# A change to a kernel

A Trainium2 kernel in raw Bass. Each change is traced through the code before it is run; then its result is given, and at the end why.

## The inputs

From the reference program:

~~~python
kernel_name = 'mk_flamingo_gated_d1_seqx_r2_0bf9e9'
~~~

The reference program's inputs, by name, type and shape:

~~~text
x: float32 [16, 256, 1024]
ctx_512: float32 [16, 256, 256]
g_xattn: float32 [1]
g_ffn: float32 [1]
L0_ffn_w_cls: float32 [64, 1024]
L0_ffn_bias: float32 [64]
L0_ffn_w_gate_up: float32 [32, 1024, 1024]
L0_ffn_w_down: float32 [32, 512, 1024]
~~~

## The kernel

This version passes the check below. Parts that the changes do not touch are left out, as marked.

~~~python
from contextlib import ExitStack
import concourse.bass as bass
from concourse import mybir
F32 = mybir.dt.float32
F16 = mybir.dt.float16
I32 = mybir.dt.int32
U32 = mybir.dt.uint32
ALU = mybir.AluOpType
ACT = mybir.ActivationFunctionType
AXX = mybir.AxisListType.X
P = 128
D = 32
G = 4
KV = 8
NH = G * KV
S = 256
T2 = S // P
H = NH * D
KB = H // P
NROUTED = 32
NALL = 64
TOPK = 8
CAP = 512
CT = CAP // P
FF = 512
FB = FF // P
# ... lines 27 to 29 left out
XS_SCALE = 64.0
C_SCALE = 16.0
W_SCALE = 256.0
A_SCALE = 32.0
M_SCALE = 32768.0
P_LOG = 12
# ... lines 36 to 42 stand in the diff
    def add(self, instruction):
        instruction.then_inc(self.sem, 1)
        self.n += 1
        return self.base + self.n
    def wait(self, value=None):
# ... lines 48 to 50 left out
def gated_block_kernel(nc, x, ctx_512, g_xattn, g_ffn, w_cls, bias, w_gate_up, w_down, out, nb=16, ne=NROUTED):
    ntok = nb * S
# ... lines 53 to 56 left out
    gu_v = w_gate_up.rearrange("e (k p) (h f) -> e p k h f", p=P, h=2)
    dn_v = w_down.rearrange("e (k p) h -> e p k h", p=P)
    pairs = nc.dram_tensor("pairs", [ntok, 2 * H], F16).ap()
    lists = nc.dram_tensor("lists", [NROUTED * CAP, 2], I32).ap()
    pairs_v = pairs.rearrange("(b t p) h -> b p t h", p=P, t=T2)
    lists_v = lists.rearrange("(e c p) w -> e p c w", p=P, c=CT)
    lists_all = lists.rearrange("(p a) w -> p (a w)", p=P)
    with ExitStack() as whole:
        stack = [whole]
        def sb(name, shape, dt=F32):
            return stack[-1].enter_context(nc.sbuf_tensor(name, shape, dt))
        def sem(name):
            return whole.enter_context(nc.semaphore(name))
        psum = whole.enter_context(nc.psum_tensor("psum", [P, 8, 512], F32))
        ident = sb("ident", [P, P], F16)
        spare = sb("spare", [P, 4])
        filled = sb("filled", [1, NROUTED], I32)
# ... lines 74 to 92 stand in the diff
        xs = sb("xs", [P, T2, 2, H], F16)
        xt = sb("xt", [P, 2, T2, KB, P], F16)
        wc = sb("wc", [P, KB, 2, NALL], F16)
        stats = sb("stats", [P, 2, T2, 2, 6])
# ... lines 97 to 102 left out
        recip = sb("recip", [P, T2, G])
# ... lines 104 to 108 left out
        tri = sb("tri", [P, P], F16)
        ones = sb("ones", [P, P], F16)
# ... lines 111 to 122 left out
        topi = sb("topi", [P, T2, TOPK], U32)
        topf = sb("topf", [P, T2, TOPK])
        left = sb("left", [P, T2, NALL])
        mask = sb("mask", [P, T2, NALL], F16)
# ... lines 127 to 138 left out
        dest = sb("dest", [P, T2 * TOPK], I32)
        entry = sb("entry", [P, T2 * TOPK, 2], I32)
        wcraw = at[0:NALL, 0].rearrange("p h d -> p (h d)")
        wcpair = phi[0:NALL, 0:2, :]
# ... lines 143 to 152 stand in the diff
        apair = sb("apair", [P, 2, FB, CAP], F16)
        ys = sb("ys", [P, CT, H])
        ps_s = psum[:, 0:2, :]
        ps_t = psum[:, 2:6, :].rearrange("p (r b) n -> p r (b n)", r=2)
        ps_v = psum[:, 6, 0:T2 * G * 33].rearrange("p (t g d) -> p t g d", t=T2, g=G)
        ps_x = psum[:, 7, :]
        ps_x16 = psum[:, 7, :].bitcast(F16)
        ps_gu = psum[:, 0:4, :].rearrange("p (r h) n -> p r h n", r=2)
        ps_y = psum[:, 4:6, :]
        ps_g16 = [psum[:, 6, :].bitcast(F16), psum[:, 7, :].bitcast(F16)]
        small_in = sem("small_in")
        x1_in, cx_in, xr_in = sem("x1_in"), sem("cx_in"), sem("xr_in")
# ... lines 165 to 172 stand in the diff
        dve_order = sem("dve_order")
        pool_order = sem("pool_order")
        setup_dve = sem("setup_dve")
        setup_act = sem("setup_act")
# ... lines 177 to 190 left out
        t_full, t_free = sem("t_full"), sem("t_free")
# ... lines 192 to 201 left out
        wpair_hi, wpair_lo = sem("wpair_hi"), sem("wpair_lo")
        gt_full, gt_free = sem("gt_full"), sem("gt_free")
        gu_full = sem("gu_full")
        sg_ready, a32_ready = sem("sg_ready"), sem("a32_ready")
        ahi_ready, alo_ready = sem("ahi_ready"), sem("alo_ready")
        y_full, y_free = sem("y_full"), sem("y_free")
        def on(b, lag):
            return not isinstance(b, int) or 0 <= b + lag < nb
        def at_step(b, n):
            return isinstance(b, int) and b == n
        def fills_of(step):
            lag = {"K": 1, "Q": 1, "M": 1, "X": -2, "L": -2, "C": -2}
            return [f for f in FILLS if on(step, {"M1": 0, "X0": -1}.get(f, lag[f[0]]))]
        def nth_fill(step, name):
            if isinstance(step, int):
                return sum(len(fills_of(i)) for i in range(-2, step)) + fills_of(step).index(name) + 1
            return nth_fill(2, name) + len(FILLS) * (step - 2)
# ... lines 219 to 224 left out
        def nth_norm1(b):
            return 2 * b - 2 + (max(0, 3 - b) if isinstance(b, int) else 0)
        def nth_norm2(b):
            return 2 * b + 5 - (max(0, b + 4 - nb) if isinstance(b, int) else 0)
        def loops(eng, step):
            for b in range(-2, 3):
                step(b, b % 2)
            with eng.Fori(0, (nb - 6) // 2) as i:
                step(2 * i + 3, 1)
                step(2 * i + 4, 0)
            for b in range(nb - 3, nb + 3):
                step(b, b % 2)
        def is_first(b):
# ... lines 238 to 247 stand in the diff
            sp.dma_start(gates[:, 0:1], g_xattn.rearrange("(a b) -> a b", a=1).to_broadcast([P, 1])).then_inc(small_in, 16)
            sp.dma_start(gates[:, 1:2], g_ffn.rearrange("(a b) -> a b", a=1).to_broadcast([P, 1])).then_inc(small_in, 16)
            sp.dma_start(bias_b[:], bias.rearrange("(a b) -> a b", a=1).to_broadcast([P, NALL])).then_inc(small_in, 16)
            sp.dma_start(wcraw, w_cls).then_inc(small_in, 16)
            sp.wait_ge(consts, 1)
            sp.dma_start(lists_all, empty[:].rearrange("p a w -> p (a w)")).then_inc(lists_set, 16)
            def load_a(b):
                if not is_first(b):
                    sp.wait_ge(qlo_ready, 2 * b)
                    sp.wait_ge(kd_ready, b)
                sp.dma_start(x1[:], x_v[b]).then_inc(x1_in, 16)
                sp.dma_start(cx[:], c_v[b].rearrange("p t (k d) -> p t k d", d=D)).then_inc(cx_in, 16)
            def maxima_rows(b, par, hf):
                sp.wait_ge(x_free, fill_m(b, hf))
                hs = hf * NH // 2
                for part in range(2):
                    sp.dma_start(qs[96 + part:97 + part, par, hs:hs + NH // 2, :],
                                 mrow[16 * part:16 * part + 16, hf, :]).then_inc(mrow_in[hf], 16)
            def load_r(b):
                if not is_first(b):
                    sp.wait_ge(x2_ready, b)
                sp.dma_start(xr[:], x_v[b]).then_inc(xr_in, 16)
            def store_x2(b):
                sp.wait_ge(x2_ready, b + 1)
                sp.dma_start(o_v[b], x2[:]).then_inc(x2_out, 16)
            def store_pairs(b):
                sp.wait_ge(xs_ready, b + 1)
                sp.dma_start(pairs_v[b], xs[:].rearrange("p t a h -> p t (a h)")).then_inc(pairs_out, 16)
            def step(b, par):
                if on(b, 2):
                    load_a(b + 2)
                if on(b, 0):
                    maxima_rows(b, par, 1)
                if on(b, -1):
                    store_x2(b - 1)
                if on(b, 0):
                    load_r(b)
                if on(b, 1):
                    maxima_rows(b + 1, 1 - par, 0)
                if on(b, -1):
# ... lines 288 to 308 stand in the diff
                sp.dma_start(slots[:, par], lists_v[e]).then_inc(slots_in[par], 16)
            loops(sp, step)
            sp.wait_ge(lists_out, 16 * T2 * TOPK * nb)
# ... lines 312 to 325 stand in the diff
        @block.gpsimd
        def _(pool):
            def const(ins):
                ins.then_inc(pool_order, 1)
# ... lines 330 to 332 left out
            const(pool.iota(empty[:], pattern=[[0, NROUTED * CT], [0, 2]], base=int(NO_SLOT), channel_multiplier=0))
            pool.memset(ident[:], 0.0).then_inc(consts, 1)
            pool.wait_ge(consts, 1)
            const(pool.affine_select(out=ident[:], in_=ident[:], compare_op=ALU.not_equal, fill=1.0, base=0,
# ... lines 337 to 351 left out
            const(pool.memset(ks[96:98, :, :, :], M_SCALE))
# ... lines 353 to 355 left out
            def carry_wait(n):
                pool.wait_ge(pool_order, n0 + n)
                pool.tensor_tensor(spare[:, 2:3], spare[:, 3:4], spare[:, 3:4], ALU.mult).then_inc(pool_order, 1)
# ... lines 359 to 370 left out
            def low_probs(b, kv):
                for tt in range(2):
                    if tt == 0 and kv % 2 == 0:
                        continue
                    u = 2 * kv + tt
                    pool.wait_ge(phi_dve if tt == 0 else phi_act, 8 * b + kv + 1)
                    if not (is_first(b) and kv < 4):
                        pool.wait_ge(v_full, 8 * b + kv - 3)
                    pool.tensor_tensor(plo[:, u % 8], prob[:, u % 4], phi[:, u % 8], ALU.subtract).then_inc(plo_pool, 1)
            def scatter(b, n0, n1):
                if n0 == 0:
                    if is_first(b):
                        pool.wait_ge(lists_set, 16)
                    pool.wait_ge(entry_ready, b + 1)
                    carry_wait(b)
                for n in range(n0, min(n1, T2 * TOPK)):
                    pool.indirect_dma_start(
                        out=lists, out_offset=bass.IndirectOffsetOnAxis(ap=dest[:, n:n + 1].bitcast(U32), axis=0),
                        in_=entry[:, n, :], in_offset=None, bounds_check=NROUTED * CAP - 1,
                        oob_is_err=False).then_inc(lists_out, 16)
            def step(b, par):
                for kv in range(KV):
                    if on(b, 0):
                        low_probs(b, kv)
                    if kv == 0 and on(b, 2):
                        norm1(b + 2)
                    if kv == 3 and on(b, -1):
                        norm2(b - 1)
                    if kv in (2, 4) and on(b, 2):
                        low_q(b + 2, par, kv // 4)
                    if on(b, -3):
                        scatter(b - 3, 3 * kv, 3 * kv + 3)
            loops(pool, step)
            pool.wait_ge(lists_out, 16 * T2 * TOPK * nb)
            pool.memset(slots[:], 0).then_inc(stage1, 1)
            pool.wait_ge(stage1, 4)
            pool.wait_ge(pairs_out, 16 * nb)
            pool.wait_ge(x2_out, 16 * nb)
            pool.memset(xg[:], 0.0).then_inc(pool_order, 1)
# ... lines 410 to 439 stand in the diff
        def _(act):
            act.wait_ge(small_in, 64)
            act.activation(tgate[:], gates[:], ACT.Tanh).then_inc(setup_act, 1)
            act.activation(wcpair[:, 0, :], wcraw, ACT.Copy, scale=W_SCALE).then_inc(setup_act, 1)
            act.wait_ge(consts, 2)
            def hi_q(b, par, t):
                if t == 0:
                    act.wait_ge(nmr_ready, nth_norm1(b))
                    if not (isinstance(b, int) and b < 2):
                        act.wait_ge(x_full, of_p(b - 2, "Q7"))
                for c in range(2):
                    act.activation(qd[:, par, t, :, c, :], x1[:, t].rearrange("p (h d) -> p h d", d=D), ACT.Identity,
                                   scale=rstd[:, 0, t:t + 1], bias=nmr[:, 0, t:t + 1]).then_inc(qhi_ready, 1)
            def hi_k(b):
                act.wait_ge(cx_in, 16 * (b + 1))
                if not is_first(b):
                    act.wait_ge(x_full, of_p(b - 1, "K1"))
                    act.wait_ge(vd_ready, b)
                for c in (0, 2):
                    act.activation(kd[:, :, :, c * D:(c + 1) * D], cx[:], ACT.Copy, scale=C_SCALE).then_inc(khi_ready, 1)
            def hi_x(b):
                act.wait_ge(nmr_ready, nth_norm2(b))
                if not is_first(b):
                    act.wait_ge(x_full, of_r(b - 1, "X3"))
                    act.wait_ge(pairs_out, 16 * b)
                for t in range(T2):
                    act.activation(xs[:, t, 0, :], x2[:, t], ACT.Identity, scale=rstd[:, 1, t:t + 1],
                                   bias=nmr[:, 1, t:t + 1]).then_inc(xhi_ready, 1)
            def k_stack(b, par, u):
                act.wait_ge(x_full, of_p(b, f"K{u}"))
                act.activation(ks[0:96, par, 4 * u:4 * u + 4, :].rearrange("p k s -> p (k s)"), ps_x16[0:96, :],
                               ACT.Copy).then_inc(x_free, 1)
            def q_stack(b, par, kv):
                act.wait_ge(x_full, of_p(b, f"Q{kv}"))
                act.activation(qs[0:96, par, G * kv:G * kv + G, :].rearrange("p k s -> p (k s)"), ps_x16[0:96, :],
                               ACT.Copy).then_inc(x_free, 1)
            def m_rows(b, hf):
                act.wait_ge(x_full, fill_m(b, hf))
                if not is_first(b):
                    act.wait_ge(mrow_in[hf], 32 * b)
                act.activation(mrow[:, hf, :], ps_x16[0:32, 0:S], ACT.Copy).then_inc(x_free, 1)
            def x_stack(b, u):
                act.wait_ge(x_full, of_r(b, f"X{u}"))
                act.activation(xt[:, u % 2, u // 2].rearrange("p k s -> p (k s)"), ps_x16[:, :],
                               ACT.Copy).then_inc(x_free, 1)
            def router_exp(b):
                act.wait_ge(lneg_ready, b + 1)
                for t in range(T2):
                    act.activation(lexp[:, t], lg[:, t], ACT.Exp, bias=lneg[:, t:t + 1],
                                   scale=1.0 / (XS_SCALE * W_SCALE)).then_inc(lexp_ready, 1)
# ... lines 490 to 493 left out
            def exps(b, kv):
                for tt in range(2):
                    u = 2 * kv + tt
                    act.wait_ge(t_full, 16 * b + u + 1)
                    if not (is_first(b) and kv < 2):
                        act.wait_ge(*(low_done(b, kv - 2, tt) if kv >= 2 else low_done(b - 1, kv + KV - 2, tt)))
                    act.activation(prob[:, u % 4], ps_t[:, tt], ACT.Exp, bias=pbias[:],
                                   scale=1.0 / (XS_SCALE * C_SCALE * float(D) ** 0.5)).then_inc(t_free, 1)
            def high_probs(b, kv):
                u = 2 * kv + 1
                act.wait_ge(t_free, 16 * b + u + 1)
                if not (is_first(b) and kv < 4):
# ... lines 506 to 522 stand in the diff
                        k_stack(b + 1, 1 - par, kv // 3)
                    if on(b, 0):
                        exps(b, kv)
                    if on(b, 1):
                        q_stack(b + 1, 1 - par, kv)
                    if on(b, 0):
                        high_probs(b, kv)
                    if kv == 1 and on(b, 0):
                        m_rows(b, 1)
                    if kv < 3 and on(b, -2):
                        x_stack(b - 2, kv + 1)
                    if kv in (1, 2) and on(b, 2):
                        hi_q(b + 2, par, kv - 1)
                    if kv == 4 and on(b, -2):
                        router_exp(b - 2)
                    if kv == 4 and on(b, -1):
                        hi_x(b - 1)
                    if kv == 4 and on(b, 2):
                        hi_k(b + 2)
                    if kv == 5 and on(b, 1):
# ... lines 543 to 549 stand in the diff
            act.activation(tgate[:, 0:1], pbias[:], ACT.Copy).then_inc(stage1, 1)
            act.wait_ge(stage1, 4)
            def silu(e, j):
                n = FB * e + j
                act.wait_ge(gu_full, 2 * n + 1)
                if not (isinstance(n, int) and n < 2):
                    act.wait_ge(a32_ready, n - 1)
                act.activation(sg[:, j % 2], ps_gu[:, j % 2, 0], ACT.Silu, scale=1.0 / (XS_SCALE * W_SCALE)).then_inc(sg_ready, 1)
            def act_hi(e, j):
                n = FB * e + j
                act.wait_ge(a32_ready, n + 1)
                if not is_first(e) and j == 0:
                    act.wait_ge(y_full, 8 * e)
                act.activation(apair[:, 0, j], a32[:, j % 2], ACT.Copy).then_inc(ahi_ready, 1)
            def y_out(e, par, m):
                n, c = m // CT, m % CT
                act.wait_ge(y_full, 8 * e + m + 1)
                if not is_first(e) and n == 0 and c == 0:
                    act.wait_ge(added, 16 * CT * e)
                act.activation(ys[:, c, n * 512:(n + 1) * 512], ps_y[:, m % 2], ACT.Copy,
                               scale=slots[:, par, c, 1:2].bitcast(F32)).then_inc(y_free, 1)
# ... lines 571 to 586 stand in the diff
            setup = Tally(dve, dve_order)
            def link(ins, tally):
                tally.add(ins)
                tally.wait()
            dve.wait_ge(setup_act, 2)
            dve.tensor_scalar(tg_at[:], tgate[:, 0:1], 1.0 / C_SCALE, None, ALU.mult).then_inc(setup_dve, 1)
            dve.tensor_scalar(tg_ff[:], tgate[:, 1:2], ROUTE_SCALE / (A_SCALE * W_SCALE), None, ALU.mult).then_inc(setup_dve, 1)
            dve.scalar_tensor_tensor(out=wcpair[:, 1, :], in0=wcraw, scalar=W_SCALE, in1=wcpair[:, 0, :],
                                     op0=ALU.mult, op1=ALU.subtract).then_inc(setup_dve, 1)
            for u in range(2):
                dve.wait_ge(wc_t, u + 1)
                dve.tensor_copy(wc[:, :, u, :], ps_x16[:, 0:KB * NALL].rearrange("p (k e) -> p k e", k=KB)).then_inc(setup_dve, 1)
            dve.wait_ge(consts, 2)
            dve.wait_ge(setup_dve, 5)
            def carry_wait(tally):
                tally.add(dve.memset(spare[:, 0:1], 0.0))
            def norm_stats(src, which, tally):
# ... lines 604 to 607 left out
                carry_wait(tally)
# ... lines 609 to 611 left out
                scale = XS_SCALE ** -2
                dve.tensor_scalar(veps[:, which], mv[:, which, :, 1], scale, LN_EPS * scale, ALU.mult, ALU.add).then_inc(var_ready, 1)
# ... lines 614 to 625 left out
            def stats_q(b, tally):
                dve.wait_ge(x1_in, 16 * (b + 1))
                norm_stats(x1, 0, tally)
            def apply_q(b, tally):
                if not is_first(b):
                    dve.wait_ge(qlo_ready, 2 * b)
                norm_shift(0, nth_norm1(b))
                norm_apply(x1, 0, nth_norm1(b), tally)
# ... lines 634 to 639 left out
            def keep_k(b, par):
                dve.wait_ge(kd_ready, b + 1)
                if not (isinstance(b, int) and b < 2):
                    dve.wait_ge(v_full, 8 * (b - 1))
                dve.tensor_copy(vd[:, par].rearrange("p t k d -> p (t k d)"), kd[:].rearrange("p t k d -> p (t k d)")).then_inc(vd_ready, 1)
            def maxima(b, kv, t):
                for pr in range(2):
                    n = 32 * b + 4 * kv + 2 * t + pr
                    dve.wait_ge(s_full, n + 1)
                    if kv % 4 == 0 and t == 0 and pr == 0 and not is_first(b):
                        dve.wait_ge(mpair_ready, 2 * b + kv // 4 - 1)
                    h = G * kv + 2 * pr
                    dve.tensor_reduce(mx[:, t, h:h + 2], ps_s[:, pr].rearrange("p (h s) -> p h s", h=2),
                                      AXX, ALU.max).then_inc(s_free, 1)
            def max_pairs(b, hf, tally):
                dve.wait_ge(s_free, 32 * b + 16 * (hf + 1))
                if not is_first(b):
# ... lines 657 to 661 left out
            def high_probs(b, kv):
                u = 2 * kv
                dve.wait_ge(t_free, 16 * b + u + 1)
                if not (is_first(b) and kv < 4):
                    dve.wait_ge(v_full, 8 * b + kv - 3)
                dve.tensor_copy(phi[:, u % 8], prob[:, u % 4]).then_inc(phi_dve, 1)
            def low_probs(b, kv):
                u = 2 * kv
                dve.wait_ge(phi_dve, 8 * b + kv + 1)
                dve.tensor_tensor(plo[:, u % 8], prob[:, u % 4], phi[:, u % 8], ALU.subtract).then_inc(plo_dve, 1)
            def heads_out(b, kv, tally):
                dve.wait_ge(v_full, 8 * b + kv + 1)
                link(dve.reciprocal(recip[:], ps_v[:, :, :, D]), tally)
                dve.tensor_tensor(at[:, :, G * kv:G * kv + G, :], ps_v[:, :, :, 0:D],
                                  recip[:].unsqueeze(3).to_broadcast([P, T2, G, D]), ALU.mult).then_inc(v_free, 1)
            def residual(b, tally):
                dve.wait_ge(xr_in, 16 * (b + 1))
                dve.wait_ge(v_free, 8 * (b + 1))
                if not is_first(b):
# ... lines 681 to 687 left out
            def low_x(b, tally):
                dve.wait_ge(qlo_ready, 2 * min(b + 4, nb) if isinstance(b, int) else 2 * (b + 4))
# ... lines 690 to 699 left out
            def router_a(b, tally):
# ... lines 701 to 705 left out
                dve.tensor_scalar(lneg[:], lmax[:], -1.0 / (XS_SCALE * W_SCALE), None, ALU.mult).then_inc(lneg_ready, 1)
            def router_b(b, tally):
# ... lines 708 to 712 left out
                carry_wait(tally)
# ... lines 714 to 716 left out
                carry_wait(tally)
# ... lines 718 to 739 left out
            def router_c(b, tally):
# ... lines 741 to 752 left out
                if not is_first(b):
# ... lines 754 to 757 left out
                dve.tensor_scalar(token[:], token[:], float(S), None, ALU.add).then_inc(entry_ready, 1)
# ... lines 759 to 761 left out
                return (N_A * on(b, 2) + N_PAIRS * (on(b, 0) + on(b, 1)) + N_OUT * (3 * on(b, -1) + 5 * on(b, 0))
                        + N_R1 * on(b, -1) + N_R2 * on(b, -2))
            def orders(b):
                if isinstance(b, int):
# ... lines 766 to 775 stand in the diff
                def scored(kv, t):
                    if kv == 0 and on(b, 0):
                        maxima(b, KV - 1, t)
                    if kv > 0 and on(b, 1):
                        maxima(b + 1, kv - 1, t)
                for kv in range(KV):
                    scored(kv, 0)
                    if kv < 3 and on(b, -1):
                        heads_out(b - 1, kv + 5, tally)
                    if kv >= 3 and on(b, 0):
                        heads_out(b, kv - 3, tally)
                    if on(b, 0):
                        high_probs(b, kv)
                        if kv % 2 == 0:
                            low_probs(b, kv)
                    scored(kv, 1)
                    if kv == 0 and on(b, 0):
                        max_pairs(b, 1, tally)
                    if kv == 0 and on(b, 2):
                        stats_q(b + 2, tally)
                    if kv == 1 and on(b, 2):
                        apply_q(b + 2, tally)
                    if kv == 2 and on(b, -1):
                        residual(b - 1, tally)
                    if kv == 3 and on(b, -2):
                        router_a(b - 2, tally)
                    if kv == 3 and on(b, 1):
                        keep_k(b + 1, 1 - par)
                    if kv == 4 and on(b, -1):
                        norm_shift(1, nth_norm2(b - 1))
                    if kv == 4 and on(b, 1):
                        max_pairs(b + 1, 0, tally)
                    if kv == 5 and on(b, -2):
                        router_b(b - 2, tally)
                    if kv == 5 and on(b, 2):
                        low_k(b + 2)
                    if kv == 6 and on(b, -1):
# ... lines 813 to 820 stand in the diff
            dve.tensor_copy(filled[:], carry[0:1, :]).then_inc(stage1, 1)
            dve.wait_ge(stage1, 4)
            def take_t(e, par, u):
                c, part = u // 2, u % 2
                dve.wait_ge(gt_full, 8 * e + u + 1)
                dve.tensor_copy(xgt[:, par, part, :, c * P:(c + 1) * P],
                                ps_g16[u % 2].rearrange("p (k t) -> p k t", k=KB)).then_inc(gt_free, 1)
            def gate_up(e, j):
                n = FB * e + j
                dve.wait_ge(gu_full, 2 * n + 2)
                dve.wait_ge(sg_ready, n + 1)
                if not (isinstance(n, int) and n < 2):
                    dve.wait_ge(alo_ready, n - 1)
                dve.scalar_tensor_tensor(out=a32[:, j % 2], in0=ps_gu[:, j % 2, 1],
                                         scalar=A_SCALE / (XS_SCALE * W_SCALE), in1=sg[:, j % 2],
                                         op0=ALU.mult, op1=ALU.mult).then_inc(a32_ready, 1)
            def act_lo(e, j):
                n = FB * e + j
                dve.wait_ge(ahi_ready, n + 1)
# ... lines 840 to 854 stand in the diff
        @block.tensor
        def _(pe):
            pe.wait_ge(consts, 2)
            pe.wait_ge(setup_act, 2)
            pe.wait_ge(setup_dve, 3)
            for u in range(2):
                if u:
                    pe.wait_ge(setup_dve, 4)
                for k in range(KB):
                    mm = pe.transpose(ps_x16[:, k * NALL:(k + 1) * NALL], wcpair[:, u, k * P:(k + 1) * P], ident[0:NALL, 0:NALL])
                mm.then_inc(wc_t, 1)
            pe.wait_ge(setup_dve, 5)
            def take_bank(n):
                if not (isinstance(n, int) and n == 1):
                    pe.wait_ge(x_free, n - 1)
            def k_transpose(b, u):
                pe.wait_ge(kd_ready, b + 1)
                take_bank(of_p(b, f"K{u}"))
                for k in range(4):
                    for t in range(T2):
                        mm = pe.transpose(ps_x16[0:96, k * S + t * P:k * S + (t + 1) * P], kd[:, t, 4 * u + k, 0:96], ident[:])
                mm.then_inc(x_full, 1)
            def q_transpose(b, par, kv):
# ... lines 878 to 880 left out
                for g in range(G):
                    for t in range(T2):
                        mm = pe.transpose(ps_x16[0:96, g * S + t * P:g * S + (t + 1) * P],
                                          qd[:, par, t, G * kv + g].rearrange("p c d -> p (c d)"), ident[:])
                mm.then_inc(x_full, 1)
            def m_transpose(b, hf):
                pe.wait_ge(mpair_ready, 2 * b + hf + 1)
                take_bank(fill_m(b, hf))
                for t in range(T2):
                    mm = pe.transpose(ps_x16[0:32, t * P:(t + 1) * P], mpair[:, hf, t].rearrange("p a h -> p (a h)"), ident[:])
                mm.then_inc(x_full, 1)
            def scores(b, par, kv, t):
                if t == 0:
                    pe.wait_ge(x_free, of_p(b, f"Q{kv}"))
                for pr in range(2):
                    n = 32 * b + 4 * kv + 2 * t + pr
                    if not (isinstance(n, int) and n < 2):
                        pe.wait_ge(s_free, n - 1)
                    for i in range(2):
                        h = G * kv + 2 * pr + i
                        mm = pe.matmul(ps_s[:, pr, i * S:(i + 1) * S], qs[0:96, par, h, t * P:(t + 1) * P],
                                       ks[0:96, par, kv, :], start=True, stop=True)
                    mm.then_inc(s_full, 1)
            def scores_t(b, par, kv):
                if kv % 4 == 0:
                    pe.wait_ge(mrow_in[kv // 4], 32 * (b + 1))
                for tt in range(2):
                    n = 16 * b + 2 * kv + tt
                    if not (isinstance(n, int) and n < 2):
                        pe.wait_ge(t_free, n - 1)
                    for pr in range(2):
                        h = G * kv + 2 * pr
                        mm = pe.matmul(ps_t[:, tt, 512 * pr:512 * pr + 512], ks[0:98, par, kv, tt * P:(tt + 1) * P],
                                       qs[0:98, par, h:h + 2, :], start=True, stop=True)
                    mm.then_inc(t_full, 1)
            def values(b, par, kv):
# ... lines 917 to 922 left out
                if not (isinstance(n, int) and n == 0):
                    pe.wait_ge(v_free, n)
                for t in range(T2):
                    for g in range(G):
                        c0 = g * S + t * P
                        for tt in range(2):
                            r = (2 * kv + tt) % 8
                            pe.matmul(ps_v[:, t, g, :], phi[:, r, c0:c0 + P], vd[:, par, tt, kv, 64:97],
                                      start=(tt == 0), stop=False)
                            pe.matmul(ps_v[:, t, g, 0:D], phi[:, r, c0:c0 + P], vd[:, par, tt, kv, D:2 * D],
                                      start=False, stop=False)
                            mm = pe.matmul(ps_v[:, t, g, :], plo[:, r, c0:c0 + P], vd[:, par, tt, kv, 64:97],
                                           start=False, stop=(tt == 1))
                mm.then_inc(v_full, 1)
            def x_transpose(b, u):
# ... lines 938 to 940 left out
                for k in range(KB):
                    mm = pe.transpose(ps_x16[:, k * P:(k + 1) * P], xs[:, u // 2, u % 2, k * P:(k + 1) * P], ident[:])
                mm.then_inc(x_full, 1)
            def logits(b):
                pe.wait_ge(x_free, of_r(b, "X3"))
                take_bank(of_r(b, "L"))
                for t in range(T2):
                    for part in range(2):
                        for k in range(KB):
                            mm = pe.matmul(ps_x[:, t * 2 * NALL:(t + 1) * 2 * NALL], xt[:, part, t, k, :],
                                           wc[:, k].rearrange("p a e -> p (a e)"), start=(part == 0 and k == 0),
                                           stop=(part == 1 and k == KB - 1))
                mm.then_inc(x_full, 1)
# ... lines 954 to 963 left out
            def step(b, par):
                def scored(kv, t):
                    if kv == 0 and on(b, 0):
                        scores(b, par, KV - 1, t)
                    if kv > 0 and on(b, 1):
                        scores(b + 1, 1 - par, kv - 1, t)
                for kv in range(KV):
                    if kv in (0, 3) and on(b, 1):
                        k_transpose(b + 1, kv // 3)
                    if on(b, 0):
                        scores_t(b, par, kv)
                    scored(kv, 0)
                    if on(b, 1):
                        q_transpose(b + 1, 1 - par, kv)
                    if kv == 0 and on(b, -2):
                        x_transpose(b - 2, 1)
                    if kv < 2 and on(b, -1):
                        values(b - 1, 1 - par, kv + KV - 2)
                    if kv >= 2 and on(b, 0):
                        values(b, par, kv - 2)
                    if kv == 1 and on(b, 0):
                        m_transpose(b, 1)
                    if kv in (1, 2) and on(b, -2):
                        x_transpose(b - 2, kv + 1)
                    if kv == 3 and on(b, -2):
                        logits(b - 2)
                    if kv == 5 and on(b, 1):
                        m_transpose(b + 1, 0)
                    if kv == 7 and on(b, -1):
                        x_transpose(b - 1, 0)
                    scored(kv, 1)
                    if kv == 7 and on(b, -2):
                        counts(b - 2)
            loops(pe, step)
            pe.wait_ge(x_free, of_r(nb - 1, "C"))
            pe.transpose(ps_x16[0:32, 0:P], ident[:, 0:32], ident[:]).then_inc(stage1, 1)
            pe.wait_ge(stage1, 4)
            def t_rows(e, us):
                for u in us:
                    c, part = u // 2, u % 2
                    if u == 0:
                        pe.wait_ge(gathered, 16 * CT * (e + 1))
                    n = 8 * e + u
                    if not (isinstance(n, int) and n < 2):
                        pe.wait_ge(gt_free, n - 1)
                    for k in range(KB):
                        mm = pe.transpose(ps_g16[u % 2][:, k * P:(k + 1) * P], xg[:, c, part, k * P:(k + 1) * P], ident[:])
                    mm.then_inc(gt_full, 1)
            TERMS = ((0, 0), (0, 1), (1, 0))
# ... lines 1013 to 1021 stand in the diff
                            mm = pe.matmul(ps_gu[:, j % 2, h, 0:nt * P], w[:, a, k, h, :], xgt[:, par, c, k, 0:nt * P],
                                           start=(k == 0 and (a, c) == (0, 0)), stop=(k == KB - 1 and a == 1))
                    mm.then_inc(gu_full, 1)
            def down(e, n2, nt):
# ... lines 1026 to 1045 stand in the diff
                if not last:
                    t_rows(e + 1, range(8))
                for n2 in range(2):
                    down(e, n2, nt)
            def step2(e, par, last):
                if is_first(e):
                    products(e, par, last, CT)
                    return
                n = pe.value_load(filled[0:1, bass.ds(e, 1)], min_val=0, max_val=ntok)
                with pe.If(n < 2 * P + 1):
                    with pe.If(n < P + 1):
                        products(e, par, last, 1)
                    with pe.Else():
                        products(e, par, last, 2)
                with pe.Else():
                    with pe.If(n < 3 * P + 1):
                        products(e, par, last, 3)
# ... lines 1063 to 1069 stand in the diff
def kernel(**inputs):
    import numpy as _np
    import concourse.bacc as _bacc
    from concourse import mybir as _mybir
# ... lines 1074 to 1086 left out
~~~

## The check

Each version is built for the chip and then run in the instruction-level simulator with its race detector on. The run must end, and the outputs must be finite and agree with the reference within bounds. A version can fail by a data race, a semaphore race, a deadlock, NaN or inf, wrong values, a read of memory that it has not written, or a refusal by the build. The simulator fills memory that was never written with NaN and refuses most reads of bytes that still belong to an earlier tile. The race detector takes semaphore waits and drains, with what follows from them, as order. Queue order serves between TensorE's matmuls and transposes, except in the row-tile case below; on another engine it does not order a compute instruction's write after an earlier compute instruction's read, whatever the distance. It also counts as data races, when nothing orders them, two engines on one PSUM bank and 32-partition quadrant, reads included; two matmuls from different row tiles of one tiling mode into one bank and quadrant; and two Pool instructions in which different Q7 cores both read or both write the same 16 partitions, the cores being counted from each operand's start partition. A wait on an engine's compute instruction covers its earlier compute instructions. Most reads of SBUF or PSUM bytes last written under another tensor's name are refused, padding included.

## Change 1, to the kernel above

~~~diff
--- before.py
+++ after.py
@@ -36,7 +36,7 @@
 NO_SLOT = float(1 << 20)
 FILLS = ["K0", "Q0", "X1", "Q1", "M1", "X2", "Q2", "X3", "K1", "Q3", "L", "Q4", "Q5", "M0", "Q6", "Q7", "X0", "C"]
 CHUNKS = FB + 2
-WRING = 3
+AHEAD = 4
 class Tally:
     def __init__(self, engine, sem, base=0):
         self.engine, self.sem, self.base, self.n = engine, sem, base, 0
@@ -74,19 +74,19 @@
         first = ExitStack()
         stack.append(first)
         qd = sb("qd", [P, 2, T2, NH, 3, D], F16)
+        x1 = sb("x1", [P, T2, H])
         qs = sb("qs", [98, 2, NH, S], F16)
-        x1 = sb("x1", [P, T2, H])
+        ks = sb("ks", [98, 2, KV, S], F16)
+        prob = sb("prob", [P, 4, G * S])
+        phi = sb("phi", [P, 8, G * S], F16)
         xr = sb("xr", [P, T2, H])
         xn = sb("xn", [P, T2, H])
         cx = sb("cx", [P, T2, KV, D])
         kd = sb("kd", [P, T2, KV, 98], F16)
         vd = sb("vd", [P, 2, T2, KV, 98], F16)
-        ks = sb("ks", [98, 2, KV, S], F16)
         mx = sb("mx", [P, T2, NH])
         mpair = sb("mpair", [P, 2, T2, 2, NH // 2], F16)
         mrow = sb("mrow", [32, 2, S], F16)
-        prob = sb("prob", [P, 4, G * S])
-        phi = sb("phi", [P, 8, G * S], F16)
         plo = sb("plo", [P, 8, G * S], F16)
         at = sb("at", [P, T2, NH, D])
         x2 = sb("x2", [P, T2, H])
@@ -143,10 +143,11 @@
         empty = sb("empty", [P, NROUTED * CT, 2], I32)
         stack.pop()
         first.close()
-        wraw = sb("wraw", [P, WRING, 2048])
-        wpair = sb("wpair", [P, WRING, 2, 2048], F16)
+        wraw = sb("wraw", [P, CHUNKS, 2048])
+        wpair = sb("wpair", [P, CHUNKS, 2, 2048], F16)
         xg = sb("xg", [P, CT, 2, H], F16)
         xgt = sb("xgt", [P, 2, 2, KB, CAP], F16)
+        gslots = sb("gslots", [P, 2, CT, 2], I32)
         slots = sb("slots", [P, 2, CT, 2], I32)
         sg = sb("sg", [P, 2, CAP])
         a32 = sb("a32", [P, 2, CAP])
@@ -165,8 +166,9 @@
         mrow_in = [sem("mrow_in0"), sem("mrow_in1")]
         x2_out, pairs_out = sem("x2_out"), sem("pairs_out")
         lists_set, lists_out = sem("lists_set"), sem("lists_out")
-        w_in = [sem(f"w_in{i}") for i in range(WRING)]
+        w_in = [sem(f"w_in{i}") for i in range(CHUNKS)]
         slots_in = [sem("slots_in0"), sem("slots_in1")]
+        gslots_in = [sem("gslots_in0"), sem("gslots_in1")]
         gathered = sem("gathered")
         added = sem("added")
         consts = sem("consts")
@@ -238,10 +240,11 @@
             return isinstance(b, int) and b == 0
         def loops2(eng, step):
             step(0, 0, False)
-            with eng.Fori(0, (ne - 2) // 2) as i:
+            with eng.Fori(0, (ne - 4) // 2) as i:
                 step(2 * i + 1, 1, False)
                 step(2 * i + 2, 0, False)
-            step(ne - 1, 1, True)
+            for e in range(ne - 3, ne):
+                step(e, e % 2, e == ne - 1)
         block = whole.enter_context(nc.Block())
         @block.sync
         def _(sp):
@@ -288,21 +291,23 @@
                     store_pairs(b - 1)
                 if at_step(b, nb - 1):
                     sp.wait_ge(x_full, of_p(nb - 1, "Q7"))
-                    for i in range(WRING):
+                    for i in range(4):
+                        weights(0, i)
+                if at_step(b, nb):
+                    sp.wait_ge(t_full, 16 * nb)
+                    for i in range(4, CHUNKS):
                         weights(0, i)
             def weights(e, i):
-                r = i % WRING
-                n = CHUNKS * e + i
-                if not (isinstance(n, int) and n < WRING):
-                    sp.wait_ge(wpair_lo, n - WRING + 1)
+                if not is_first(e):
+                    sp.wait_ge(wpair_lo, CHUNKS * (e - 1) + i + 1)
                 if i < FB:
                     for h in range(2):
-                        sp.dma_start(wraw[:, r, :].rearrange("p (k h f) -> p k h f", k=KB, h=2)[:, :, h, :],
-                                     gu_v[e][:, :, h, i * P:(i + 1) * P]).then_inc(w_in[r], 16)
+                        sp.dma_start(wraw[:, i, :].rearrange("p (k h f) -> p k h f", k=KB, h=2)[:, :, h, :],
+                                     gu_v[e][:, :, h, i * P:(i + 1) * P]).then_inc(w_in[i], 16)
                 else:
                     for h in range(2):
-                        sp.dma_start(wraw[:, r, h * 1024:(h + 1) * 1024].rearrange("p (k f) -> p k f", k=FB // 2),
-                                     dn_v[e][:, 2 * h:2 * h + 2, (i - FB) * 512:(i - FB + 1) * 512]).then_inc(w_in[r], 16)
+                        sp.dma_start(wraw[:, i, h * 1024:(h + 1) * 1024].rearrange("p (k f) -> p k f", k=FB // 2),
+                                     dn_v[e][:, 2 * h:2 * h + 2, (i - FB) * 512:(i - FB + 1) * 512]).then_inc(w_in[i], 16)
             def get_slots(e, par):
                 if not (isinstance(e, int) and e < 2):
                     sp.wait_ge(added, 16 * CT * (e - 1))
@@ -312,14 +317,19 @@
             sp.wait_ge(stage1, 4)
             sp.wait_ge(x2_out, 16 * nb)
             sp.wait_ge(pairs_out, 16 * nb)
+            def get_gslots(e, par):
+                if not (isinstance(e, int) and e < 2):
+                    sp.wait_ge(gathered, 16 * CT * (e - 1))
+                sp.dma_start(gslots[:, par], lists_v[e]).then_inc(gslots_in[par], 16)
+            get_gslots(0, 0)
+            get_gslots(1, 1)
             get_slots(0, 0)
             def step2(e, par, last):
+                if not isinstance(e, int) or e + 2 < ne:
+                    get_gslots(e + 2, par)
                 if not last:
                     get_slots(e + 1, 1 - par)
-                for i in range(WRING, CHUNKS):
-                    weights(e, i)
-                if not last:
-                    for i in range(WRING):
+                    for i in range(CHUNKS):
                         weights(e + 1, i)
             loops2(sp, step2)
             sp.wait_ge(added, 16 * CT * ne)
@@ -410,30 +420,32 @@
             n0 += nb + 1
             pool.wait_ge(pool_order, n0)
             def gather(e, par):
-                pool.wait_ge(slots_in[par], 8 * e + 16 if par == 0 else 8 * (e + 1))
+                pool.wait_ge(gslots_in[par], 8 * e + 16 if par == 0 else 8 * (e + 1))
                 if not is_first(e):
                     pool.wait_ge(gt_full, 8 * e)
-                carry_wait(0 if is_first(e) else (CT + 1) * (e - 1) + 1)
+                carry_wait(e if isinstance(e, int) and e < 2 else (CT + 1) * (e - 2) + 2)
                 for c in range(CT):
                     pool.indirect_dma_start(
                         out=xg[:, c].rearrange("p a h -> p (a h)"), out_offset=None, in_=pairs,
-                        in_offset=bass.IndirectOffsetOnAxis(ap=slots[:, par, c, 0:1].bitcast(U32), axis=0),
+                        in_offset=bass.IndirectOffsetOnAxis(ap=gslots[:, par, c, 0:1].bitcast(U32), axis=0),
                         bounds_check=ntok - 1, oob_is_err=False).then_inc(gathered, 16)
             def add(e, par, last):
+                pool.wait_ge(slots_in[par], 8 * e + 16 if par == 0 else 8 * (e + 1))
                 if not is_first(e):
                     pool.wait_ge(added, 16 * CT * e)
                 for c in range(CT):
                     pool.wait_ge(y_free, 8 * e + 5 + c)
-                    carry_wait((CT + 1) * e + c + (2 if not last else 1))
+                    carry_wait((CT + 1) * e + c + 3 - (max(0, e + 3 - ne) if isinstance(e, int) else 0))
                     pool.indirect_dma_start(
                         out=o_rows, out_offset=bass.IndirectOffsetOnAxis(ap=slots[:, par, c, 0:1].bitcast(U32), axis=0),
                         in_=ys[:, c, :], in_offset=None, bounds_check=ntok - 1, oob_is_err=False,
                         compute_op=ALU.add).then_inc(added, 16)
             def step2(e, par, last):
-                if not last:
-                    gather(e + 1, 1 - par)
+                if not isinstance(e, int) or e + 2 < ne:
+                    gather(e + 2, par)
                 add(e, par, last)
             gather(0, 0)
+            gather(1, 1)
             loops2(pool, step2)
             pool.wait_ge(added, 16 * CT * ne)
         @block.scalar
@@ -506,17 +518,13 @@
                     act.wait_ge(v_full, 8 * b + kv - 3)
                 act.activation(phi[:, u % 8], prob[:, u % 4], ACT.Copy).then_inc(phi_act, 1)
             def split_hi(e, i):
-                n = CHUNKS * e + i
-                r = i % WRING
-                act.wait_ge(w_in[r], 32 * (2 * e + i // WRING + 1))
-                if i >= WRING:
-                    act.wait_ge(gu_full, 2 * (FB * e + i - WRING + 1))
-                elif not is_first(e):
-                    if i == 0:
-                        act.wait_ge(gu_full, 2 * FB * e)
+                act.wait_ge(w_in[i], 32 * (e + 1))
+                if not is_first(e):
+                    if i < FB:
+                        act.wait_ge(gu_full, 2 * (FB * (e - 1) + i + 1))
                     else:
-                        act.wait_ge(y_full, 8 * e - 8 + 4 * i)
-                act.activation(wpair[:, r, 0], wraw[:, r], ACT.Copy, scale=W_SCALE).then_inc(wpair_hi, 1)
+                        act.wait_ge(y_full, 8 * (e - 1) + 4 * (i - FB + 1))
+                act.activation(wpair[:, i, 0], wraw[:, i], ACT.Copy, scale=W_SCALE).then_inc(wpair_hi, 1)
             def step(b, par):
                 for kv in range(KV):
                     if kv in (0, 3) and on(b, 1):
@@ -543,7 +551,7 @@
                         m_rows(b + 1, 0)
                     if kv == 7 and on(b, -1):
                         x_stack(b - 1, 0)
-                    if kv in (4, 5) and at_step(b, nb):
+                    if kv >= 4 and at_step(b, nb):
                         split_hi(0, kv - 4)
             loops(act, step)
             act.wait_ge(lexp_ready, 2 * nb)
@@ -571,16 +579,16 @@
             def step2(e, par, last):
                 act.wait_ge(slots_in[par], 8 * e + 16 if par == 0 else 8 * (e + 1))
                 for j in range(FB):
-                    if j + 2 < CHUNKS:
-                        split_hi(e, j + 2)
                     silu(e, j)
+                    if AHEAD + j < CHUNKS:
+                        split_hi(e, AHEAD + j)
+                    elif not last:
+                        split_hi(e + 1, AHEAD + j - CHUNKS)
                     act_hi(e, j)
                 for m in range(8):
-                    if m == 0 and not last:
-                        split_hi(e + 1, 0)
-                    if m == 4 and not last:
-                        split_hi(e + 1, 1)
                     y_out(e, par, m)
+                    if m in (1, 5) and not last:
+                        split_hi(e + 1, 2 + m // 4)
             loops2(act, step2)
         @block.vector
         def _(dve):
@@ -766,10 +774,8 @@
                     return sum(own(i) for i in range(-2, b))
                 return orders(3) + own(3) * (b - 3)
             def split_lo(e, i):
-                n = CHUNKS * e + i
-                r = i % WRING
-                dve.wait_ge(wpair_hi, n + 1)
-                dve.scalar_tensor_tensor(out=wpair[:, r, 1], in0=wraw[:, r], scalar=W_SCALE, in1=wpair[:, r, 0],
+                dve.wait_ge(wpair_hi, CHUNKS * e + i + 1)
+                dve.scalar_tensor_tensor(out=wpair[:, i, 1], in0=wraw[:, i], scalar=W_SCALE, in1=wpair[:, i, 0],
                                          op0=ALU.mult, op1=ALU.subtract).then_inc(wpair_lo, 1)
             def step(b, par):
                 tally = Tally(dve, dve_order, orders(b))
@@ -813,8 +819,8 @@
                         low_x(b - 1, tally)
                     if kv == 7 and on(b, -2):
                         router_c(b - 2, tally)
-                    if kv in (4, 5) and at_step(b, nb):
-                        split_lo(0, kv - 4)
+                    if kv > 4 and at_step(b, nb):
+                        split_lo(0, kv - 5)
                 tally.close(own(b))
             loops(dve, step)
             dve.wait_ge(x_free, of_r(nb - 1, "C"))
@@ -840,15 +846,17 @@
                 dve.tensor_tensor(apair[:, 1, j], a32[:, j % 2], apair[:, 0, j], ALU.subtract).then_inc(alo_ready, 1)
             def step2(e, par, last):
                 for j in range(FB):
-                    if j + 2 < CHUNKS:
-                        split_lo(e, j + 2)
                     gate_up(e, j)
+                    if AHEAD + j - 1 < CHUNKS:
+                        split_lo(e, AHEAD + j - 1)
+                    elif not last:
+                        split_lo(e + 1, AHEAD + j - 1 - CHUNKS)
                     act_lo(e, j)
                 if not last:
                     for u in range(8):
                         take_t(e + 1, 1 - par, u)
-                    split_lo(e + 1, 0)
-                    split_lo(e + 1, 1)
+                    for i in range(1, AHEAD - 1):
+                        split_lo(e + 1, i)
             for u in range(8):
                 take_t(0, 0, u)
             loops2(dve, step2)
@@ -1013,9 +1021,11 @@
             def up(e, par, j, nt):
                 n = FB * e + j
                 pe.wait_ge(wpair_lo, CHUNKS * e + j + 1)
+                if j == 0:
+                    pe.wait_ge(gt_free, 8 * e + 8)
                 if not (isinstance(n, int) and n < 2):
                     pe.wait_ge(a32_ready, n - 1)
-                w = wpair[:, j % WRING].rearrange("p a (k h f) -> p a k h f", k=KB, h=2)
+                w = wpair[:, j].rearrange("p a (k h f) -> p a k h f", k=KB, h=2)
                 for h in range(2):
                     for k in range(KB):
                         for a, c in TERMS:
@@ -1026,20 +1036,17 @@
                 i = FB + n2
                 pe.wait_ge(wpair_lo, CHUNKS * e + i + 1)
                 pe.wait_ge(alo_ready, FB * (e + 1))
-                w = wpair[:, i % WRING].rearrange("p a (k h) -> p a k h", k=FB)
-                for c in range(CT):
+                w = wpair[:, i].rearrange("p a (k h) -> p a k h", k=FB)
+                for c in range(nt):
                     m = CT * n2 + c
                     n = 8 * e + m
                     if not (isinstance(n, int) and n < 2):
                         pe.wait_ge(y_free, n - 1)
-                    if c >= nt:
-                        pe.matmul(ps_y[:, m % 2, 0:2], ident[:], ident[:, 0:2], start=True, stop=True).then_inc(y_full, 1)
-                        continue
                     for k in range(FB):
                         for a, o in ((0, 0), (1, 0), (0, 1)):
                             mm = pe.matmul(ps_y[:, m % 2], apair[:, o, k, c * P:(c + 1) * P], w[:, a, k, :],
                                            start=(k == 0 and (a, o) == (0, 0)), stop=(k == FB - 1 and o == 1))
-                    mm.then_inc(y_full, 1)
+                    mm.then_inc(y_full, 1 if c < nt - 1 else 1 + CT - nt)
             def products(e, par, last, nt):
                 for j in range(FB):
                     up(e, par, j, nt)
@@ -1063,7 +1070,6 @@
                     with pe.Else():
                         products(e, par, last, 4)
             t_rows(0, range(8))
-            pe.wait_ge(gt_free, 8)
             loops2(pe, step2)
 _INS = ['x', 'ctx_512', 'g_xattn', 'g_ffn', 'L0_ffn_w_cls', 'L0_ffn_bias', 'L0_ffn_w_gate_up', 'L0_ffn_w_down']
 _OUTS = [((16, 256, 1024), 'float32')]
~~~

### Trace

1. Hunks in order.
   - WRING=3 goes; AHEAD=4, with CHUNKS=6.
   - First-stage order becomes qd, x1, qs, ks, prob, phi, xr...
   - wraw and wpair grow to 6 chunks. gslots, 6 w_in semaphores and 2 gslots_in semaphores appear.
   - loops2: 14 loop trips, then e=29, 30, 31.
   - SP: weights(0,0..3) at step nb-1, weights(0,4..5) at step nb; one slot per chunk; get_gslots.
   - Pool: gather runs two experts ahead, with new carry numbers and a slots_in wait in add.
   - ACT and DVE: new split_hi and split_lo schedule and waits.
   - PE: gt_free wait in up, dummy matmuls removed, last y_full increment is 1+CT-nt.

2. Byte map from the base of the first stage. qd 0-24576, x1 to 32768, qs to 65536 (par 0 ends at 49152), ks to 73728, prob to 90112, phi to 106496. wraw chunks are 8192 B: 0-2 on qd, 3 on x1, 4-5 on qs par 0. wpair starts at 49152: chunks 0-1 on qs par 1, 2 on ks, 3 on prob slots 0-1, 4 on prob slots 2-3, 5 on phi. The second stage ends at 98304+16384+32768+64+64+4096+4096+8192+16384 = 180352 B, plus ident, spare and filled. That is well below 208 KiB.

3. May weights(0,0..3) land at step 15? SP waits `x_full, of_p(nb-1, "Q7")`, so every qd transpose is complete. x1 feeds qd, and load_a itself treats `qlo_ready` as the release of x1. The q_transpose head waits are left out, but its operand includes the low part. The residual reads xr, not x1. Chunks 4-5 wait `t_full` >= 256, the last scores_t. Earlier scores precede it on PE, whose matmuls complete in order, and the maxima-row DMAs were waited on by PE. Closed.

4. Are wpair chunks 0-3 free when ACT writes them at step 16, kv 4-7? qs and ks: exps(15,7) waited t_full 256. Chunk 3 covers prob slots 0-1, last used by kv=6 of block 15. exps(15,7) only waits for kv=5's low parts, so exps alone does not release them. But hi_x(15) stands before split_hi(0,0) at kv 4. It waits for nmr_ready of norm2(15), which follows residual(15), heads_out(15,7) and v_full 128. The final values consume phi and plo of every kv (its head waits are left out, its operands are printed). That chain covers Pool's and DVE's reads of prob.

5. DVE split_lo(0,0..2) at kv 5-7 needs wpair_hi 1, 2, 3, which ACT makes at kv 4, 5, 6. Is there a circle with router_c(14)? Its count needs bank 7 after X0. ACT's x_stack(15,0) at kv 7 needs low_x(15), at DVE kv 6. split_lo(0,1) after it needs only ACT kv 5. No circle.

6. `pool.memset(slots[:], 0)` comes before the stage1 wait. slots now lies at 147520. plo starts at 106496+8192+8192+2048+3136+6272+256+256+1024 = 135872 and ends at 152256, so slots falls inside plo. Pool first waits all lists_out; the scatters waited entry_ready 16, which DVE produces after heads_out(15,7) and v_full 128. plo is dead by then. gslots is fully written by DMA after stage1 >= 4.

7. Chunk order. ACT: e=0 gets 0-3 early; in step e, j=0,1 give 4,5; j=2,3 give (e+1) 0,1; m=1,5 give 2,3. DVE: 0-2 early; j=0,1,2 give 3,4,5; j=3 gives (e+1) 0, then 1,2. The counts 6e+i+1 match. At e=31, j=2,3 on ACT and j=3 on DVE stop.

8. Reuse of wpair. split_hi(e+1,0) waits gu_full 8e+2, both halves of up(e,0); chunk 3 waits 8e+8; chunks 4 and 5 wait y_full 8e+4 and 8e+8. split_lo follows through wpair_hi. wraw[i] reloads after wpair_lo 6(e-1)+i+1, which implies ACT's read too. w_in[i] holds one expert's two DMAs at a time and waits for 32(e+1), the full sum.

9. Gather. gslots_in par 0: e=0,2 wait 16,32; par 1: e=1,3 wait 16,32. Could `gathered` be met by two experts' DMAs at once? gather(e+2) waits gt_full 8(e+2), and t_rows(e+1) had waited gathered 64(e+2). So gathers never overlap across experts, and the get_gslots wait on 64(e+1) is sound. xg is likewise read out before its rewrite.

10. Carry counts: gather(0)=0, gather(1)=1, gather(2)=2, add(0)=3..6, gather(3)=7 = 5*1+2. Middle: e=10 gather 52, adds 53-56. End: e=29 gather 147, adds 148-151; e=30 has no gather, adds 152-155 = 150+3-1+c; e=31 adds 156-159 = 155+3-2+c. Exact.

11. split_lo(e+1,0) now precedes take_t(e+1), so wpair_lo no longer implies xgt. The added `gt_free, 8 * e + 8` in up covers that, also for e=0.

12. down with nt=1: c=0 increments y_full by 4, while ACT reads m=0..3 from banks 4,5,4,5. PE's m=4 writes bank 4 after y_free 8e+3, so ACT's m=2 read is over; ACT's m=3 uses bank 5. The next expert's m=0 and m=1 wait 8e+7 and 8e+8. nt=2 and nt=3 obey the same waits. Unwritten rows read older finite bank data, since e=0 runs with CT, and their slots are out of bounds for the add. The lump also lands only after the group's last matmul, so apair and weight releases hold. The Trainium skill says compute semaphores step by 1; whether a larger compute step is refused is not shown.

13. Cycle search, middle expert. SP get_slots(e+1) needs add(e-1), which needs y_out(e-1). That needs weights(e,2..3), issued after get_slots(e), which needs only add(e-2). Pool gather(e+2) needs t_rows(e+1), fed by gather(e+1) from the previous step and by take_t. ACT's m=1 and m=5 splits need weights released by wpair_lo 6e+3 and 6e+4. Everything points backwards.

14. No fault found. The riskiest access is ACT's early write of wpair chunk 3 over prob slots 0-1, closed by `act.wait_ge(nmr_ready, nth_norm2(b))` in hi_x. What remains is the multi-step y_full increment and the unseen head waits. The forecast is a pass.

Verdict before the run: it passes the check (chance of passing: 86 in 100).

### Result

The version passed the check.

## Why change 1 passed

A near version failed with a data race:

~~~text
RaceCondition: Single-core race (core 0)
READ(xgt) without proper synchronization with prior op WRITE(xgt) which is DVE instruction #2133, but this READ is only synchronized with DVE instructions through #2132.
Prior Instruction I-5858 : DVE TensorCopy wait:S[gt_full]>=15 out=[dt.float16@xgt_set+8576:[[16384, 128], [512, 8], [1, 128]]] in=[dt.float16@psum_set+6144:[[8192, 128], [1, 1024]]]  update:S[gt_free]++1
[cut]
~~~

From that version to this one (the hunks that bear on the fault; 8 others are left out):

~~~diff
--- before.py
+++ after.py
@@ -835,14 +848,14 @@
                 for j in range(FB):
                     gate_up(e, j)
+                    if AHEAD + j - 1 < CHUNKS:
+                        split_lo(e, AHEAD + j - 1)
+                    elif not last:
+                        split_lo(e + 1, AHEAD + j - 1 - CHUNKS)
                     act_lo(e, j)
-                    if AHEAD + j < CHUNKS:
-                        split_lo(e, AHEAD + j)
-                    elif not last:
-                        split_lo(e + 1, AHEAD + j - CHUNKS)
                 if not last:
                     for u in range(8):
                         take_t(e + 1, 1 - par, u)
-                    split_lo(e + 1, 2)
-                    split_lo(e + 1, 3)
+                    for i in range(1, AHEAD - 1):
+                        split_lo(e + 1, i)
             for u in range(8):
                 take_t(0, 0, u)
@@ -1009,4 +1022,6 @@
                 n = FB * e + j
                 pe.wait_ge(wpair_lo, CHUNKS * e + j + 1)
+                if j == 0:
+                    pe.wait_ge(gt_free, 8 * e + 8)
                 if not (isinstance(n, int) and n < 2):
                     pe.wait_ge(a32_ready, n - 1)
@@ -1056,5 +1071,4 @@
                         products(e, par, last, 4)
             t_rows(0, range(8))
-            pe.wait_ge(gt_free, 8)
             loops2(pe, step2)
 _INS = ['x', 'ctx_512', 'g_xattn', 'g_ffn', 'L0_ffn_w_cls', 'L0_ffn_bias', 'L0_ffn_w_gate_up', 'L0_ffn_w_down']
~~~

The easiest place to break is the hand-over of `xgt` from DVE to PE. In the opening kernel `split_lo(e + 1, 0)` followed all eight `take_t(e + 1, ...)`, so `wpair_lo` in `up` also covered them. After the change the `j` loop issues `split_lo(e + 1, 0)` first (4+3-1-6=0), so `wpair_lo` 6(e+1)+1 can be met before any `take_t`. The new line `pe.wait_ge(gt_free, 8 * e + 8)`, at `j == 0`, covers all eight copies.

The near version also put `split_lo(e + 1, 0)` ahead of the copies, but outside `t_rows` PE waited `gt_free` only once, for 8, before the loop. Its message names the copy with `gt_full` >= 15, which is e=1, u=6. Offset 8576 = 8192+384 is parity 1, part 0, c=3. Coverage stopped one copy earlier: `t_rows` at u=7 waits `gt_free` for 8+7-1=14, hence u=5. The reader is likely `up(1, 0, ...)`, which the message does not print. The present line waits for 16 there.

The deciding rule is in the message: a read must be synchronized with the prior write itself. A wait on a DVE instruction covers only that one and earlier ones.

On a chip. No chip run of this version is shown, and a pass in the simulator leaves that open.

The trace in hindsight. The forecast was right. Step 11 decided it: `wpair_lo` no longer implies `xgt`, and the added `gt_free` wait restores the order, for e=0 too. It did not work out that the remaining cover would stop at 14 of 16. Steps 3 and 4 rested partly on head waits that are left out, and step 12 left open whether a compute increment above 1 is refused. The pass settles that the build accepts `1 + CT - nt`, and that no race was reported at the early weight writes; whether the simulated run took a branch with `nt` below `CT`, where the increment is above 1, is not shown. Step 14 ranked `wpair` chunk 3 over `prob` as riskiest; no run shown tests that guard by removing it.

To carry over. When a producer's instructions are reordered so that one semaphore's increment moves ahead of other writes, check every consumer that relied on that semaphore to cover those writes. Compute the exact count its remaining waits guarantee against the last write it reads.
